# A change to a kernel

A Trainium2 kernel in raw Bass. Each change is traced through the code before it is run; then its result is given, and at the end why.

## The inputs

From the reference program:

~~~python
kernel_name = 'mk_seq_preln_d1_jaxref_r8_d7b363'
_drawn_inputs = setup_inputs
def setup_inputs(seed: int=0):
    np.random.seed(seed)
    _w = jnp.asarray
    def _L0_attn_setup():
        import jax, jax.numpy as jnp
        import numpy as np
        NUM_HEADS = 16
        DIM = 128
        key = jax.random.key(seed)
        kx, kwq, kbq, kwk, kbk = jax.random.split(key, 5)
        B, N, C = (2, 256, DIM)
        s = 1.0 / np.sqrt(C)
        return {'x': jax.random.normal(kx, (B, N, C), dtype=jnp.float32), 'Wq': jax.random.normal(kwq, (C, C), dtype=jnp.float32) * s, 'bq': jax.random.normal(kbq, (C,), dtype=jnp.float32) * 0.01, 'Wk': jax.random.normal(kwk, (C, C), dtype=jnp.float32) * s, 'bk': jax.random.normal(kbk, (C,), dtype=jnp.float32) * 0.01}
    _L0_attn_in = _L0_attn_setup()
    def _L0_ffn_setup():
        import jax, jax.numpy as jnp
        import numpy as np
        D_MODEL = 128
        N_EXPERTS = 8
        TOP_K = 2
        FFN_HIDDEN = 4 * D_MODEL
        key = jax.random.key(seed)
        ks = jax.random.split(key, 6)
        def xavier(k, shape):
            fan_in, fan_out = (shape[-2], shape[-1])
            lim = jnp.sqrt(6.0 / (fan_in + fan_out))
            return jax.random.uniform(k, shape, jnp.float32, -lim, lim)
        x = jax.random.normal(ks[0], (4, 256, D_MODEL), jnp.float32)
        w_gate = xavier(ks[1], (N_EXPERTS, D_MODEL))
        W1 = xavier(ks[2], (N_EXPERTS, D_MODEL, FFN_HIDDEN))
        b1 = jnp.zeros((N_EXPERTS, FFN_HIDDEN), jnp.float32)
        W2 = xavier(ks[3], (N_EXPERTS, FFN_HIDDEN, D_MODEL))
        b2 = jnp.zeros((N_EXPERTS, D_MODEL), jnp.float32)
        return {'x': x, 'w_gate': w_gate, 'W1': W1, 'b1': b1, 'W2': W2, 'b2': b2}
    _L0_ffn_in = _L0_ffn_setup()
    _d = {'L0_attn_x': _L0_attn_in['x'], 'L0_attn_Wq': _L0_attn_in['Wq'], 'L0_attn_bq': _L0_attn_in['bq'], 'L0_attn_Wk': _L0_attn_in['Wk'], 'L0_attn_bk': _L0_attn_in['bk'], 'L0_ffn_w_gate': _L0_ffn_in['w_gate'], 'L0_ffn_W1': _L0_ffn_in['W1'], 'L0_ffn_b1': _L0_ffn_in['b1'], 'L0_ffn_W2': _L0_ffn_in['W2'], 'L0_ffn_b2': _L0_ffn_in['b2']}
    _x0 = _d['L0_attn_x']
    _d['L0_attn_x'] = jax.random.normal(jax.random.fold_in(jax.random.key(seed), 1), (4, 512, 128), dtype=_x0.dtype)
    del _x0
    return _d
def setup_inputs(seed=0):
    import zlib
    import numpy as np
    out = dict(_drawn_inputs(seed))
    spreads = {'L0_ffn_b1': (0.0, 0.1), 'L0_ffn_b2': (0.0, 0.1)}
    factors = {'L0_attn_bq': 37.686, 'L0_attn_bk': 3.684}
    for name, (base, spread) in spreads.items():
        noise = np.random.default_rng([zlib.crc32(name.encode()), seed]).standard_normal(out[name].shape)
        drawn = base * np.exp(spread * noise) if base else spread * noise
        out[name] = jnp.asarray(drawn.astype(out[name].dtype))
    for name, factor in factors.items():
        out[name] = (out[name] * factor).astype(out[name].dtype)
    return out
~~~

## The kernel

This version passes the check below. Parts that the changes do not touch are left out, as marked.

~~~python
from contextlib import ExitStack
import numpy as np
import concourse.bass as bass
from concourse import mybir
ALU = mybir.AluOpType
ACT = mybir.ActivationFunctionType
AX = mybir.AxisListType
F32 = mybir.dt.float32
F16 = mybir.dt.float16
U32 = mybir.dt.uint32
I32 = mybir.dt.int32
P = 128
WSCALE = 64.0
EPS = 1e-5
def preln_attention_moe(nc, x, wq, bq, wk, bk, w_gate, W1, b1, W2, b2, out):
    B, N, C = x.shape
    H, Dh = 16, C // 16
    E, _, F = W1.shape
    T = N // P
    G = H // 4
# ... lines 21 to 24 left out
    NF = B // 2
    ROW = C + 2
    TOKS = 2 * N * 2
# ... lines 28 to 32 left out
    SCALE = float(C) ** -0.5
    assert C == P and Dh == 8 and N == 512
    with ExitStack() as ctx:
        def sb(name, shape, dt):
            return ctx.enter_context(nc.sbuf_tensor(name, shape, dt))
        def psum(name, shape, dt):
            return ctx.enter_context(nc.psum_tensor(name, shape, dt))
        def sem(name):
            return ctx.enter_context(nc.semaphore(name))
        xs = [nc.dram_tensor(f"xs{f}", [SLOTS_F, 2 * ROW], F16, kind="Internal").ap() for f in range(NF)]
        yt = [nc.dram_tensor(f"yt{f}", [TOKS + SLOTS_F, C], F32, kind="Internal").ap() for f in range(NF)]
        ident = sb("ident", [P, P], F32)
        ident16 = sb("ident16", [P, P], F16)
        iota8 = sb("iota8", [P, E], F32)
        neg_half = sb("neg_half", [P, T], F32)
        tri = sb("tri", [P, P], F16)
        ones = sb("ones", [P, P], F16)
        two = sb("two", [P, P], F16)
# ... lines 51 to 57 left out
        wpk = sb("wpk", [P, E, WB], F16)
        b2p = sb("b2p", [P, E, P], F16)
        wblk = sb("wblk", [P, RW, WB], F16)
# ... lines 61 to 71 left out
        xT = sb("xT", [P, N], F32)
        qkf = sb("qkf", [P, T, 2 * C], F32)
        q_aug = sb("q_aug", [P, 2, T, H, 32], F16)
        k_aug = sb("k_aug", [P, T, H, 32], F16)
        v_aug = sb("v_aug", [P, 2, T, H, 32], F32)
        qT0 = sb("qT0", [P, 2, G, N], F16)
        qT1 = sb("qT1", [P, 2, N], F16)
        kT = sb("kT", [P, G, N], F16)
        kTm = sb("kTm", [P, 2, G, 4, N], F16)
        probs = sb("probs", [P, 4, 2, N], F32)
        avs = sb("avs", [P, 2, N], F32)
        rden = sb("rden", [P, 2, T, 4], F32)
        att = sb("att", [P, T, C], F32)
        x1 = sb("x1", [P, B, T, C], F32)
        x2f = att[:, :, :].rearrange("p t c -> p (t c)")
        x2s32 = sb("x2s", [P, T, ROW], F32)
        x2s = x2s32[:, :, :].bitcast(F16)
# ... lines 89 to 95 left out
        wgt = sb("wgt", [P, B, T, 2], F32)
# ... lines 97 to 100 left out
        chosen = sb("chosen", [P, T, E], F16)
# ... lines 102 to 107 left out
        pos_f = sb("pos_f", [P, 2, T], F32)
        pos = sb("pos", [P, B, 2, T], U32)
        excess = sb("excess", [P, E], F32)
        tail_at = sb("tail_at", [P, E], F32)
        room = sb("room", [P, E], F32)
        ends = sb("ends", [P, 2, E], F32)
        jump = sb("jump", [P, E], F32)
        past = sb("past", [P, T, E], F32)
        upto = sb("upto", [P, NB, 2, E], F32)
        exp_s = sb("exp_s", [P, 2, NB], F32)
        exp_f = sb("exp_f", [P, NF, NB], F32)
        exp_i = sb("exp_i", [P, NF, NB + 1], I32)
        same = sb("same", [P, NF, NB], F32)
        dest = sb("dest", [P, NF, NB], U32)
        xg32 = sb("xg", [P, 4 * XR, ROW], F32)
        xg = xg32[:, :, :].bitcast(F16)
        xgT = sb("xgT", [P, 2, 4, 2, P], F16)
        grid_i = xgT[:, :, :, :, :].rearrange("p q j a n -> p (q j a n)").bitcast(I32)
        iota8i = grid_i[:, 0:E]
        thr_i = grid_i[:, E:5 * E].rearrange("p (e k) -> p e k", k=4)
        blk_i = grid_i[:, 5 * E:5 * E + NB * E].rearrange("p (j e) -> p j e", e=E)
        spare_i = grid_i[:, 5 * E + NB * E:5 * E + NB * E + NB]
        dest_i = grid_i[:, 480:480 + T]
        rows = grid_i[0:NROW, 512:512 + P].bitcast(F32)
        w1_flat = w1[:, :, :].rearrange("p e h -> p (e h)")
        hf = w1_flat[:, 0:HR * F].rearrange("p (r h) -> p r h", r=HR)
        ysb = w1_flat[:, HR * F:(HR + 3) * F].rearrange("p (q j c) -> p q j c", q=3, c=C)
# ... lines 135 to 149 stand in the diff
        s_wf = [sem("s_w1"), sem("s_w2")]
        s_bst = sem("s_bst")
        s_zero = sem("s_zero")
        s_fill = sem("s_fill")
        s_grid = sem("s_grid")
        s_wz = sem("s_wz")
        s_wfs = sem("s_wfs")
        s_wh = sem("s_wh")
        s_wl = sem("s_wl")
        s_b16 = sem("s_b16")
        s_bh = sem("s_bh")
        s_bl = sem("s_bl")
        x_in = [sem(f"x_in{b}") for b in range(B)]
        ln_ve = [sem("ln1_ve"), sem("ln2_ve")]
        ln_rstd = [sem("ln1_rstd"), sem("ln2_rstd")]
        ln_done = [sem("ln1_done"), sem("ln2_done")]
        misc_full = sem("misc_full")
        misc_free = sem("misc_free")
        xT_full = sem("xT_full")
        xT_done = sem("xT_done")
        qk_full = sem("qk_full")
        qk_done = sem("qk_done")
        aug_hi = sem("aug_hi")
        aug_lo = sem("aug_lo")
        s_aug0 = sem("s_aug0")
        s_aug_v = sem("s_aug_v")
        s_kTm = sem("s_kTm")
        kT_full = sem("kT_full")
        kT_done = sem("kT_done")
        qT_full = sem("qT_full")
        qT_done = sem("qT_done")
        km_in = [sem("km01_in"), sem("km23_in")]
        sm_full = sem("sm_full")
        sm_max = sem("sm_max")
        st_full = sem("st_full")
        exp_done = sem("exp_done")
        av_step = sem("av_step")
        av_done = sem("av_done")
        x1_done = sem("x1_done")
        x2hi_done = sem("x2hi_done")
        x2lo_done = sem("x2lo_done")
        chosen_done = sem("chosen_done")
        pos_done = sem("pos_done")
        ex_done = sem("ex_done")
        lg_shift = sem("lg_shift")
        gexp_done = sem("gexp_done")
        scat = sem("scat")
        xg_in = [sem(f"xg_in{r}") for r in range(XR)]
        dest_done = sem("dest_done")
        w_in = [sem(f"w_in{i}") for i in range(RW)]
        up_full = sem("up_full")
        b1_done = sem("b1_done")
        gelu_done = sem("gelu_done")
        down_done = sem("down_done")
        yev_done = sem("yev_done")
        y_sent = [[sem(f"y_sent{f}{r}") for r in range(3)] for f in range(NF)]
        yg_in = [sem(f"yg_in{b}") for b in range(B)]
        res_done = sem("res_done")
        out_dma = sem("out_dma")
# ... lines 209 to 215 stand in the diff
        WARM = 9
        W_SLOTS = (0, 1, 2, 7, 8, 9, 12, 13)
        def blocks_after(b):
            return range(NF * NB) if b == B - 1 else range(0)
        def steps(b):
            return NF * NB + LAG if b == B - 1 else 0
        def ring_sent(gq):
            return 16 * sum(group_len(k) for k in range(gq % 3, gq + 1, 3) if k // NQ == gq // NQ)
        def group_of(v):
            return NQ * (v // NB) + v % NB // 4
        def group_len(gq):
            return 4 if gq % NQ < NQ - 1 else NB - 4 * (NQ - 1)
        def group_first(gq):
            return NB * (gq // NQ) + 4 * (gq % NQ)
        def slots(b):
            return range(4 * G if b < B - 1 else 4 * G + 1)
        IN_SLOT = {
            0: {2: ("x", 1), 3: ("pr", 1, 0), 4: ("pr", 1, 1), 6: ("k", 1, 0), 7: ("out", 0, 0), 8: ("k", 1, 1),
                9: ("q", 1, 0), 10: ("q", 1, 1), 11: ("out", 0, 1), 14: ("out", 0, 2)},
        }
        for b in range(1, B):
            IN_SLOT[b] = {2: ("out", b - 1, 3), 5: ("x2", b - 1), 7: ("lg", b - 1), 10: ("rk", b - 1), 12: ("out", b, 0),
                          13: ("out", b, 1), 14: ("out", b, 2)}
            if b < B - 1:
                IN_SLOT[b].update({0: ("x", b + 1), 1: ("pr", b + 1, 0), 3: ("pr", b + 1, 1), 6: ("k", b + 1, 0),
                                   8: ("k", b + 1, 1), 9: ("q", b + 1, 0), 11: ("q", b + 1, 1)})
            else:
                IN_SLOT[b].update({15: ("xg", 0)})
        def qr_of_slot(b, s):
            if s in QR:
                return ("qr", b, QR.index(s))
            if b < B - 1 and s == 4 * G - 1:
# ... lines 248 to 261 left out
        for b in range(B):
# ... lines 263 to 265 left out
                misc_order += misc_of_step(b, i)
        misc_no = {job: n for n, job in enumerate(misc_order)}
        def sm_count_slot(b, s):
            return 5 if b == 0 and s < 4 else 4
        sm_slot, m_next = {}, LEAD
        for b in range(B):
            for s in slots(b):
                m_end = min(m_next + sm_count_slot(b, s), B * SM_N)
                sm_slot[b, s] = [divmod(m, SM_N) for m in range(m_next, m_end)]
                m_next = m_end
        assert m_next == B * SM_N
        block = ctx.enter_context(nc.Block())
        @block.sync
        def _(sp):
            sp.dma_start(xt[:, 0, :, :], x[0].rearrange("(t p) c -> p t c", p=P)).then_inc(x_in[0], 16)
            sp.dma_start(wqk[:, 0:C], wq).then_inc(s_w, 16)
            sp.dma_start(wqk[:, C:2 * C], wk).then_inc(s_w, 16)
            sp.dma_start(bqk[:, 0:C], bq.partition_broadcast(P)).then_inc(s_w, 16)
            sp.dma_start(bqk[:, C:2 * C], bk.partition_broadcast(P)).then_inc(s_w, 16)
            sp.dma_start(w1[:, :, :], W1.rearrange("e d h -> d e h")).then_inc(s_wf[0], 16)
            sp.dma_start(rows[0:E, :], w_gate).then_inc(s_rows, 16)
            sp.dma_start(rows[E:NROW, :], b1.rearrange("e (c h) -> (e c) h", h=P)).then_inc(s_rows, 16)
            for b in (1, 2):
                sp.dma_start(xt[:, b, :, :], x[b].rearrange("(t p) c -> p t c", p=P)).then_inc(x_in[b], 16)
            sp.dma_start(w2[:, :, :].rearrange("p e (c d) -> p e c d", c=HC),
                         W2.rearrange("e (c p) d -> p e c d", p=P)).then_inc(s_wf[1], 16)
            def spread_k(b, n):
# ... lines 293 to 299 stand in the diff
                else:
                    sp.wait_ge(misc_free, misc_no["k", b, n] + 1)
                gs = slice(2 * n, 2 * n + 2)
                for j in range(4):
                    sp.dma_start(kTm[32 * j:32 * j + 32, b % 2, gs, j, :], kT[32 * j:32 * j + 32, gs, :]).then_inc(km_in[n], 16)
            def load_slots(gq):
                f, q = gq // NQ, gq % NQ
                sp.wait_ge(scat, 16 * 8 * 2 * (f + 1))
                if gq >= XR:
                    sp.wait_ge(misc_full, misc_no["xg", gq - XR] + 1)
                    sp.wait_ge(dest_done, gq - XR + 1)
                js = slice(4 * q, 4 * q + group_len(gq))
                sp.dma_start(xg[:, 4 * (gq % XR):4 * (gq % XR) + group_len(gq), :],
                             xs[f].rearrange("(j p) c -> p j c", p=P)[:, js, :]).then_inc(xg_in[gq % XR], 16)
            def fetch_weights(v):
                f, j = v // NB, v % NB
                if v == 0:
                    sp.wait_ge(s_wl, E)
                    sp.wait_ge(s_bl, 1)
                    sp.wait_ge(s_bh, 2)
                if j == 0:
                    sp.wait_ge(ex_done, f + 1)
                if v >= RW:
                    sp.wait_ge(b1_done, v - RW + 1)
                e = sp.value_load(exp_i[0:1, f, j:j + 1], min_val=0, max_val=E - 1)
                sp.dma_start(wblk[:, v % RW, :].bitcast(U32),
                             wpk[:, bass.ds(e, 1), :].bitcast(U32).rearrange("p a w -> p (a w)")).then_inc(w_in[v % RW], 16)
            def load_results(b):
                f = b // 2
                for r in range(3):
                    sp.wait_ge(y_sent[f][r], ring_sent(NQ * f + 3 + r))
                rows_b = slice(2 * N * (b % 2), 2 * N * (b % 2) + 2 * N)
                sp.dma_start(yg[:, b, :, :, :], yt[f][rows_b, :].rearrange("(t p r) c -> p t r c", p=P, r=2)).then_inc(yg_in[b], 16)
            def store_out(b):
                sp.wait_ge(res_done, b + 1)
                sp.dma_start(out[b].rearrange("(t p) c -> p t c", p=P), x1[:, b, :, :]).then_inc(out_dma, 16)
            for n in range(2):
                spread_k(0, n)
            for r0 in (0, 32):
                sp.dma_start(bst[r0:r0 + 1, :, :], b2.unsqueeze(0)).then_inc(s_bst, 16)
            sp.wait_ge(s_zero, 1)
            for f in range(NF):
                for j0 in range(0, NB, 8):
                    js = slice(j0, min(j0 + 8, NB))
                    sp.dma_start(xs[f].rearrange("(j p) c -> p j c", p=P)[:, js, :], xg[:, 0:js.stop - j0, :]).then_inc(s_fill, 16)
            for b in range(B):
                if b == 1:
                    sp.wait_ge(x1_done, G)
                    sp.dma_start(xt[:, 0, :, :], x[3].rearrange("(t p) c -> p t c", p=P)).then_inc(x_in[3], 16)
                if b < B - 1:
# ... lines 350 to 355 left out
            for v in blocks_after(B - 1):
                if v + RW in blocks_after(B - 1):
# ... lines 358 to 371 left out
            sp.wait_ge(out_dma, 16 * B)
        @block.gpsimd
        def _(pool):
# ... lines 375 to 400 left out
            pool.memset(kTm[:, 0, :, :, :], 0.0).then_inc(s_kTm, 1)
# ... lines 402 to 419 left out
            pool.memset(kTm[:, 1, :, :, :], 0.0).then_inc(s_kTm, 1)
            def lo_part(b, n):
                pool.wait_ge(aug_hi, 5 * b + 2 * n + 1)
                qb = q_aug[:, b % 2, :, :, :]
                dst, hi, c0 = [(k_aug[:, :, :, 16:24], k_aug[:, :, :, 0:8], C), (qb[:, :, :, 8:16], qb[:, :, :, 0:8], 0)][n]
                pool.tensor_tensor(dst, qkf[:, :, c0:c0 + C].rearrange("p t (h d) -> p t h d", d=Dh), hi,
# ... lines 426 to 472 left out
            for b in range(1, B):
                add_out(b - 1, 3)
                inv_sqrt(b - 1, 1)
                if b < B - 1:
# ... lines 477 to 480 left out
                if b < B - 1:
                    lo_part(b + 1, 1)
                if b == 1:
                    inv_sqrt(3, 0)
                scatter_all(b - 1)
                for g in range(3):
                    add_out(b, g)
            add_out(3, 3)
            inv_sqrt(3, 1)
            rest_x2(3)
            scatter_all(3)
            for gq in range(NF * NQ):
                send_results(gq)
        @block.scalar
        def _(act):
            qv = qkf[:, :, 0:C].rearrange("p t (h d) -> p t h d", d=Dh)
            kv = qkf[:, :, C:2 * C].rearrange("p t (h d) -> p t h d", d=Dh)
            def hi_part(b, n):
                if b == 0:
                    act.wait_ge(qk_done, 2)
                else:
                    act.wait_ge(misc_free, misc_no["pr", b, 1] + 1)
                if b == 0 and n < 4:
                    act.wait_ge(s_aug0, 3)
                if b == 0 and n == 4:
                    act.wait_ge(s_aug_v, 1)
                qb, vb = q_aug[:, b % 2, :, :, :], v_aug[:, b % 2, :, :, :]
                dst, src = [(k_aug[:, :, :, 0:8], kv), (k_aug[:, :, :, 8:16], kv), (qb[:, :, :, 0:8], qv),
                            (qb[:, :, :, 16:24], qv), (vb[:, :, :, 0:8], kv)][n]
# ... lines 510 to 516 stand in the diff
                act.wait_ge(km_in[n], 64 * b)
                act.activation(kT[:, 2 * n:2 * n + 2, :].rearrange("p g n -> p (g n)"), MISC16,
                               ACT.Copy).then_inc(misc_free, 1)
            def take_xT(b):
                act.wait_ge(misc_full, misc_no["x", b] + 1)
                act.activation(xT[:, :], MISC[:, :], ACT.Copy).then_inc(misc_free, 1)
            def take_qT(b, n):
                act.wait_ge(misc_full, misc_no["q", b, n] + 1)
                act.activation(qT0[:, b % 2, 2 * n:2 * n + 2, :].rearrange("p g n -> p (g n)"), MISC16,
                               ACT.Copy).then_inc(misc_free, 1)
            def ln_apply(b, ln):
                act.wait_ge(ln_rstd[ln], b + 1)
                if ln == 1 and b >= 1:
                    act.wait_ge(x2lo_done, b)
                    act.wait_ge(x2hi_done, b)
                src = x1[:, b, :, :] if ln else xt[:, b % 3, :, :]
                for t in range(T):
                    act.activation(xn[:, ln, t, :], src[:, t, :], ACT.Identity, scale=rstd[:, ln, t:t + 1],
                                   bias=shift[:, ln, t:t + 1]).then_inc(ln_done[ln], 1)
            def take_qr(b, g):
                act.wait_ge(misc_full, misc_no["qr", b, g] + 1)
                act.activation(qT1[:, g % 2, :], MISC16[:, 0:N], ACT.Copy).then_inc(misc_free, 1)
            for n in range(4):
                hi_part(0, n)
            for n in range(2):
                first_kT(n)
            hi_part(0, 4)
            act.wait_ge(misc_full, misc_no["rows",] + 1)
            act.activation(cols[:, :], MISC[:, 0:E], ACT.Copy).then_inc(s_bh, 1)
            act.activation(b1_all, MISC[:, E:NROW].rearrange("p (e c) -> p e c", c=HC), ACT.Copy, scale=WSCALE).then_inc(misc_free, 1)
# ... lines 547 to 552 left out
            def gelu(v):
# ... lines 554 to 556 left out
                act.activation(hf[:, v % HR, :], hb[:, v % 2, :], ACT.Gelu, scale=1.0 / WSCALE).then_inc(gelu_done, 1)
            def take_y(gq):
# ... lines 559 to 562 left out
                act.activation(ysb[:, gq % 3, 0:n, :].rearrange("p j c -> p (j c)"), Y[gq % 2][:, 0:P * n],
                               ACT.Copy).then_inc(yev_done, 1)
            def gate_exp(b):
                act.wait_ge(lg_shift, b + 1)
                act.activation(gexp[:, :, :], lsh[:, :, :], ACT.Exp).then_inc(gexp_done, 1)
# ... lines 568 to 584 left out
            def split_w1(e):
                act.wait_ge(s_wf[0], 16)
                act.activation(w1[:, e, :], w1[:, e, :], ACT.Copy, scale=WSCALE).then_inc(s_wfs, 1)
                act.wait_ge(s_wfs, e + 1)
                act.activation(wpk[:, e, 0:F], w1[:, e, :], ACT.Copy).then_inc(s_wh, 1)
            def split_bias(k):
                if k == 0:
                    act.wait_ge(s_bst, 32)
                    act.wait_ge(s_wz, 1)
                    act.activation(bst[32:33, :, :], bst[32:33, :, :], ACT.Copy, scale=WSCALE).then_inc(s_wfs, 1)
                if k == 1:
                    act.wait_ge(s_wfs, E + 1)
                    act.activation(bst16[32:33, :, :], bst[32:33, :, :], ACT.Copy).then_inc(s_b16, 1)
                if k == 2:
                    act.activation(b2p[0:1, :, :], bst[0:1, :, :], ACT.Copy, scale=WSCALE).then_inc(s_bh, 1)
            def empty_misc(job):
                if job[0] == "x":
                    take_xT(job[1])
                if job[0] == "q":
                    take_qT(job[1], job[2])
                if job[0] == "k":
                    take_kT(job[1], job[2])
                if job[0] == "qr":
                    take_qr(job[1], job[2])
                if job[0] == "xg":
                    take_xg(job[1])
                if job[0] == "x2":
                    take_x2(job[1])
                if job[0] == "lg":
                    take_logits(job[1])
                if job[0] == "rk":
                    take_ranks(job[1])
# ... lines 617 to 634 stand in the diff
                        for n in ((0, 1), (2, 3), (4,))[s - (5 if b == 0 else 4)]:
                            hi_part(b + 1, n)
                    if b == 0 and s == 1:
                        ln_apply(1, 0)
                    if b <= 1 and s == 8:
                        ln_apply(b + 2, 0)
                    if b >= 1 and s == 4:
                        ln_apply(b - 1, 1)
                    if b == 0 and s in W_SLOTS:
                        split_w1(W_SLOTS.index(s))
                    if b == 0 and s >= 14:
                        split_bias(s - 14)
                    if b == 1 and s == 0:
                        split_bias(2)
                    if b >= 1 and s == 11:
                        gate_exp(b - 1)
                    if s % 4 == 0 and G * b + s // 4 >= 1:
                        take_av(G * b + s // 4 - 1)
                for i in range(steps(b)):
                    for v in todo[i:i + 1]:
                        gelu(v)
                    for job in misc_of_step(b, i):
                        empty_misc(job)
                    if i == 2:
                        ln_apply(b, 1)
                    if i == 6:
                        gate_exp(b)
                    for v in todo[i - LAG - 1:i - LAG] if i > LAG else []:
                        if v + 1 == group_first(group_of(v)) + group_len(group_of(v)):
                            take_y(group_of(v))
                for v in todo[steps(b) - LAG - 1:] if b else []:
                    if v + 1 == group_first(group_of(v)) + group_len(group_of(v)):
                        take_y(group_of(v))
        @block.vector
        def _(dve):
            chain = [0]
            def link(ins):
                chain[0] += 1
                ins.then_inc(dve_chain, 1)
                dve.wait_ge(dve_chain, chain[0])
            def ln_stats(ln, src):
                for t in range(T):
                    last = dve.bn_stats(stats[:, ln, t, :], src[:, t, :])
                link(last)
            def ln_aggregate(ln):
                for t in range(T):
                    last = dve.bn_aggr(mv[:, ln, t, :], stats[:, ln, t, :])
                link(last)
                dve.tensor_scalar(minus[:, ln, :], mv[:, ln, :, 0], -1.0, None, ALU.mult)
                dve.tensor_scalar(ve[:, ln, :], mv[:, ln, :, 1], EPS, None, ALU.add).then_inc(ln_ve[ln], 1)
            def first_apply():
                dve.wait_ge(ln_rstd[0], 1)
                for t in range(T):
                    dve.tensor_scalar(xn[:, 0, t, :], xt[:, 0, t, :], mv[:, 0, t, 0:1], rstd[:, 0, t:t + 1],
# ... lines 689 to 695 stand in the diff
                dve.wait_ge(aug_hi, 5 * b)
                dve.wait_ge(aug_lo, 2 * b)
                dve.tensor_tensor(qkf[:, 2 * n:2 * n + 2, :], MISC[:, :].rearrange("p (t c) -> p t c", t=2),
                                  bqk[:, :].unsqueeze(1).broadcast_to([P, 2, 2 * C]), ALU.add).then_inc(misc_free, 1)
            def first_lo_part(n):
                dve.wait_ge(aug_hi, 2 * n + 1)
                qb = q_aug[:, 0, :, :, :]
                dst, hi, c0 = [(k_aug[:, :, :, 16:24], k_aug[:, :, :, 0:8], C), (qb[:, :, :, 8:16], qb[:, :, :, 0:8], 0)][n]
                dve.tensor_tensor(dst, qkf[:, :, c0:c0 + C].rearrange("p t (h d) -> p t h d", d=Dh), hi,
# ... lines 705 to 723 stand in the diff
                link(dve.reciprocal(rden[:, g % 2, :, :], ot[:, :, :, 8]))
                cols_g = slice(32 * g, 32 * g + 32)
                dve.tensor_tensor(att[:, :, cols_g].rearrange("p t (j d) -> p t j d", d=Dh),
                                  ot[:, :, :, 0:8],
                                  rden[:, g % 2, :, :].unsqueeze(3).broadcast_to([P, T, 4, Dh]),
                                  ALU.mult).then_inc(misc_free, 1)
            def per_tile(a, n):
                return a.unsqueeze(2).broadcast_to([P, T, n])
            def top_values(b):
                dve.wait_ge(misc_free, misc_no["lg", b] + 1)
                for t in range(T):
                    last = dve.max(top[:, t, :], lgs[:, t, :])
                link(last)
            def top_experts():
                for t in range(T):
                    last = dve.max_index(topi[:, t, :], top[:, t, :], lgs[:, t, :])
                link(last)
            def name_top(b):
                dve.wait_ge(x2hi_done, b + 1)
                link(dve.tensor_copy(topf[:, :, :], topi[:, :, 0:2]))
                address(b)
            def choose(b):
                for r in range(2):
                    last = dve.tensor_tensor(pickd[:, r, :, :], iota8[:, :].unsqueeze(1).broadcast_to([P, T, E]),
                                             per_tile(topf[:, :, r], E), ALU.is_equal)
                link(last)
                dve.tensor_tensor(chosen[:, :, :], pickd[:, 0, :, :], pickd[:, 1, :, :], ALU.max).then_inc(chosen_done, 1)
# ... lines 751 to 753 left out
            def address(b):
                dve.tensor_scalar(x2s32[:, :, C], dest0[:, :], float(2 * N * (b % 2)), None, ALU.add)
                dve.tensor_copy(x2s32[:, :, C + 1], topf[:, :, 0])
            def count_new(b):
# ... lines 758 to 763 left out
                link(dve.tensor_reduce(nblk[:, 0, E:2 * E], over[:, :, :], AX.X, ALU.add))
# ... lines 765 to 791 left out
            def place(b):
# ... lines 793 to 795 left out
                link(dve.tensor_reduce(pos_f[:, :, :], pos_p[:, :, :, :], AX.X, ALU.add))
# ... lines 797 to 802 left out
            def name_blocks(f):
                link(dve.tensor_reduce(exp_s[:, 0, :], upto[:, :, :, :].rearrange("p j h e -> p j (h e)"), AX.X, ALU.add))
# ... lines 805 to 815 left out
            def gate_weights(b):
                dve.wait_ge(gexp_done, b + 1)
                link(dve.tensor_reduce(gsum[:, :], gexp[:, :, :], AX.X, ALU.add))
# ... lines 819 to 821 left out
            def add_b1(v):
# ... lines 823 to 825 left out
                dve.tensor_tensor(hb[:, v % 2, :].rearrange("p (c n) -> p c n", c=HC),
                                  UP[v % 2].rearrange("p (c n) -> p c n", c=HC),
# ... lines 828 to 839 left out
            def empty_misc(job):
                if job[0] == "pr":
# ... lines 842 to 847 left out
            def second_stats(b):
                dve.wait_ge(x1_done, G * (b + 1))
# ... lines 850 to 893 left out
            dve.memset(q_aug[:, 0, :, :, :].rearrange("p t h r -> p (t h r)").bitcast(U32), 0).then_inc(s_aug0, 1)
# ... lines 895 to 907 left out
            for m in range(0, LEAD, 2):
                first_row_max(m)
            for b in range(B):
                todo = blocks_after(b)
                for s in slots(b):
# ... lines 913 to 923 left out
                    if b == 0 and s == 3:
                        dve.memset(q_aug[:, 1, :, :, :].rearrange("p t h r -> p (t h r)").bitcast(U32), 0).then_inc(s_aug0, 1)
                    if b == 0 and s == 7:
                        read_grid()
                    if b == B - 1 and s == 15:
# ... lines 929 to 965 left out
        def _(pe):
            def turn_x(b, dst):
                for t in range(T):
                    pe.wait_ge(ln_done[0], T * b + t + 1)
                    last = pe.transpose(dst[:, P * t:P * t + P], xn[:, 0, t, :], ident[:, :])
                return last
            def project(t, dst):
                return pe.matmul(dst[:, 256 * (t % 2):256 * (t % 2) + 256], xT[:, P * t:P * t + P], wqk[:, :],
                                 start=True, stop=True)
            def turn_k(b, n, dst):
                pe.wait_ge(aug_hi, 5 * b + 2)
                pe.wait_ge(aug_lo, 2 * b + 1)
                for g in (2 * n, 2 * n + 1):
                    for t in range(T):
                        last = pe.transpose(dst[:, N * (g % 2) + P * t:N * (g % 2) + P * t + P],
                                            k_aug[:, t, 4 * g:4 * g + 4, :].rearrange("p h r -> p (h r)"), ident16[:, :])
                return last
            def turn_q(b, n, dst):
                pe.wait_ge(aug_hi, 5 * b + 4)
                pe.wait_ge(aug_lo, 2 * b + 2)
                for g in (2 * n, 2 * n + 1):
                    for t in range(T):
                        last = pe.transpose(dst[:, N * (g % 2) + P * t:N * (g % 2) + P * t + P],
                                            q_aug[:, b % 2, t, 4 * g:4 * g + 4, :].rearrange("p h r -> p (h r)"), ident16[:, :])
                return last
            def score_max(b, m):
                if m % 32 == 0 or (b == 0 and m == LEAD):
                    pe.wait_ge(km_in[m // 32], 64 * (b + 1))
                if b == 0 and m == LEAD:
# ... lines 995 to 1016 stand in the diff
                for t in range(T):
                    last = pe.transpose(MISC16[:, P * t:P * t + P],
                                        q_aug[:, b % 2, t, 4 * g:4 * g + 4, :].rearrange("p h r -> p (h r)"), ident16[:, :])
# ... lines 1020 to 1040 stand in the diff
                last.then_inc(av_step, 1)
            def turn_out(b, g):
                pe.wait_ge(av_done, G * b + g + 1)
                for t in range(T):
                    last = pe.transpose(MISC[:, P * t:P * t + P], avs[:, g % 2, P * t:P * t + P], ident[:, :])
                return last
            def turn_xg(gq):
                pe.wait_ge(xg_in[gq % XR], 16 * (gq // XR + 1))
                for j in range(group_len(gq)):
                    for a in range(2):
                        last = pe.transpose(MISC16[:, P * (2 * j + a):P * (2 * j + a) + P],
                                            xg[:, 4 * (gq % XR) + j, P * a:P * a + P], ident16[:, :])
                return last
            def turn_x2(b):
                for t in range(T):
                    pe.wait_ge(ln_done[1], T * b + t + 1)
                    last = pe.transpose(MISC[:, P * t:P * t + P], xn[:, 1, t, :], ident[:, :])
                return last
            def logits(b):
                pe.wait_ge(misc_free, misc_no["x2", b] + 1)
                for t in range(T):
                    last = pe.matmul(MISC[:, E * t:E * t + E], x2f[:, P * t:P * t + P], cols[:, :], start=True, stop=True)
                return last
            expert = {}
            def pick_expert(v):
                f, j = v // NB, v % NB
                if j == 0:
                    pe.wait_ge(ex_done, f + 1)
                expert[v] = pe.value_load(exp_i[0:1, f, j:j + 1], min_val=0, max_val=E - 1)
            def up(v):
# ... lines 1071 to 1076 left out
                dst, wb = UP[v % 2], wblk[:, v % RW, :]
# ... lines 1078 to 1084 left out
            def down(v):
# ... lines 1086 to 1090 left out
                dst = Y[gq % 2][:, P * j:P * j + P]
# ... lines 1092 to 1108 left out
            def fill_misc(job):
# ... lines 1110 to 1112 left out
                if job[0] == "pr":
                    pe.wait_ge(misc_free, misc_no["x", job[1]] + 1)
                    project(2 * job[2], MISC)
                    last = project(2 * job[2] + 1, MISC)
                if job[0] == "k":
                    last = turn_k(job[1], job[2], MISC16)
                if job[0] == "q":
                    last = turn_q(job[1], job[2], MISC16)
                if job[0] == "qr":
                    last = turn_qr(job[1], job[2])
                if job[0] == "out":
                    last = turn_out(job[1], job[2])
                if job[0] == "xg":
                    last = turn_xg(job[1])
                if job[0] == "x2":
                    last = turn_x2(job[1])
                if job[0] == "lg":
                    last = logits(job[1])
                if job[0] == "rk":
                    last = rank_tokens(job[1])
                last.then_inc(misc_full, 1)
            pe.wait_ge(s_const, 3)
            pe.wait_ge(s_aug0, 1)
            for _ in range(WARM):
                pe.matmul(AV[:, :], ident16[:, :], q_aug[:, 0, 0, :, :].rearrange("p h r -> p (h r)"), start=True, stop=True)
            turn_x(0, SM[0]).then_inc(xT_full, 1)
            pe.wait_ge(s_w, 64)
            pe.wait_ge(xT_done, 1)
            for n in range(2):
# ... lines 1142 to 1150 stand in the diff
                first_score_max(m)
            fill_misc(("qr", 0, 0))
            for b in range(B):
                for s in slots(b):
                    sm = sm_slot[b, s]
                    for bb, m in sm[0:1]:
                        score_max(bb, m)
                    if s < 4 * G:
                        score_pair(b, s, 0)
                    for bb, m in sm[1:2]:
                        score_max(bb, m)
                    if s < 4 * G:
                        score_pair(b, s, 1)
                    for bb, m in sm[2:3]:
                        score_max(bb, m)
                    for job in misc_of_slot(b, s):
                        if job[0] != "qr":
                            fill_misc(job)
                    if s >= 1 or b >= 1:
                        values(4 * G * b + s - 1)
                    if qr_of_slot(b, s) is not None:
                        fill_misc(qr_of_slot(b, s))
                    for bb, m in sm[3:]:
# ... lines 1174 to 1180 stand in the diff
                    for v in todo[i:i + 1]:
                        up(v)
                    for job in misc_of_step(b, i):
                        fill_misc(job)
                    if i >= LAG:
                        for v in todo[i - LAG:i - LAG + 1]:
                            down(v)
_INS = ["L0_attn_x", "L0_attn_Wq", "L0_attn_bq", "L0_attn_Wk", "L0_attn_bk",
        "L0_ffn_w_gate", "L0_ffn_W1", "L0_ffn_b1", "L0_ffn_W2", "L0_ffn_b2"]
def kernel(**inputs):
    import concourse.bacc as bacc
    from concourse.bass_utils import run_bass_kernel_spmd
    nc = bacc.Bacc("TRN2", target_bir_lowering=False, num_devices=1)
    arrays, args = {}, []
    for name in _INS:
        a = np.ascontiguousarray(inputs[name])
        arrays[name] = a
        args.append(nc.dram_tensor(name, a.shape, mybir.dt.from_np(a.dtype), kind="ExternalInput").ap())
    args.append(nc.dram_tensor("out", inputs["L0_attn_x"].shape, F32, kind="ExternalOutput").ap())
    preln_attention_moe(nc, *args)
    r = run_bass_kernel_spmd(nc, [arrays], core_ids=[0])
    return r.results[0]["out"]
~~~

## The check

Each version is built for the chip and then run in the instruction-level simulator with its race detector on. The run must end, and the outputs must be finite and agree with the reference within bounds. A version can fail by a data race, a semaphore race, a deadlock, NaN or inf, wrong values, a read of memory that it has not written, or a refusal by the build. The simulator fills memory that was never written with NaN and refuses most reads of bytes that still belong to an earlier tile. The race detector takes semaphore waits and drains, with what follows from them, as order. Queue order serves between TensorE's matmuls and transposes, except in the row-tile case below; on another engine it does not order a compute instruction's write after an earlier compute instruction's read, whatever the distance. It also counts as data races, when nothing orders them, two engines on one PSUM bank and 32-partition quadrant, reads included; two matmuls from different row tiles of one tiling mode into one bank and quadrant; and two Pool instructions in which different Q7 cores both read or both write the same 16 partitions, the cores being counted from each operand's start partition. A wait on an engine's compute instruction covers its earlier compute instructions. Most reads of SBUF or PSUM bytes last written under another tensor's name are refused, padding included.

## Change 1, to the kernel above

~~~diff
--- before.py
+++ after.py
@@ -135,15 +135,16 @@
         hb = w1_flat[:, (HR + 3) * F:(HR + 5) * F].rearrange("p (r h) -> p r h", r=2)
         b1_all = wpk[:, :, 2 * F:WB].bitcast(F32)
         yg = probs[:, :, :, :].rearrange("p a i n -> p (a i n)").rearrange("p (b t r c) -> p b t r c", b=B, t=T, r=2)
-        SM = [psum(f"SM{i}", [P, N], F32) for i in range(2)]
-        ST = psum("ST", [P, 2, 2, N], F32)
+        SS = psum("SS", [P, 6, N], F32)
+        ST = [SS[:, i, :] for i in range(3)]
+        SM = [SS[:, 3 + i, :] for i in range(3)]
         AV = psum("AV", [P, N], F32)
         MISC = psum("MISC", [P, N], F32)
         MISC16 = MISC[:, :].bitcast(F16)
-        SM16 = [s[:, :].bitcast(F16) for s in SM]
-        ST16 = [ST[:, 1, i, :].bitcast(F16) for i in range(2)]
-        UP = [ST[:, 0, i, :] for i in range(2)]
-        Y = [ST[:, 1, i, :] for i in range(2)]
+        K16 = [SS[:, 3 + i, :].bitcast(F16) for i in range(2)]
+        Q16 = [SS[:, i, :].bitcast(F16) for i in (2, 5)]
+        UP = ST[0:2]
+        Y = SM[0:2]
         s_const = sem("s_const")
         s_w = sem("s_w")
         s_rows = sem("s_rows")
@@ -209,7 +210,7 @@
         dve_chain = sem("dve_chain")
         pool_chain = sem("pool_chain")
         SM_N = 4 * H
-        PAIRS = G * 4 * 2
+        HEADS = G * 4 * 4
         LAG = 2
         LEAD = 16
         QR = [-1, 3, 7, 11]
@@ -293,7 +294,7 @@
                 if b <= 1:
                     sp.wait_ge(s_kTm, b + 1)
                 else:
-                    sp.wait_ge(exp_done, PAIRS * (b - 1))
+                    sp.wait_ge(exp_done, HEADS * (b - 1))
                     sp.wait_ge(sm_max, SM_N * (b - 1))
                 if b == 0:
                     sp.wait_ge(kT_done, n + 1)
@@ -510,7 +511,7 @@
                 act.activation(dst, src, ACT.Copy).then_inc(aug_hi, 1)
             def first_kT(n):
                 act.wait_ge(kT_full, n + 1)
-                act.activation(kT[:, 2 * n:2 * n + 2, :].rearrange("p g n -> p (g n)"), SM16[n],
+                act.activation(kT[:, 2 * n:2 * n + 2, :].rearrange("p g n -> p (g n)"), K16[n],
                                ACT.Copy).then_inc(kT_done, 1)
             def take_kT(b, n):
                 act.wait_ge(misc_full, misc_no["k", b, n] + 1)
@@ -617,18 +618,18 @@
             def take_av(gg):
                 act.wait_ge(av_step, 4 * (gg + 1))
                 act.activation(avs[:, gg % 2, :], AV[:, :], ACT.Copy).then_inc(av_done, 1)
-            def weights(b, s, pr):
-                n = PAIRS * b + 2 * s + pr
+            def weights(b, s, j):
+                n = HEADS * b + 4 * s + j
                 act.wait_ge(st_full, n + 1)
-                if n >= 4:
-                    act.wait_ge(av_step, (n - 4) // 2 + 1)
-                act.activation(probs[:, n % 4, :, :], ST[:, n % 2, :, :], ACT.Exp, scale=SCALE).then_inc(exp_done, 1)
+                if n >= 8:
+                    act.wait_ge(av_step, (n - 8) // 4 + 1)
+                act.activation(probs[:, n // 2 % 4, n % 2, :], ST[n % 3], ACT.Exp, scale=SCALE).then_inc(exp_done, 1)
             for b in range(B):
                 todo = blocks_after(b)
                 for s in slots(b):
                     if s < 4 * G:
-                        weights(b, s, 0)
-                        weights(b, s, 1)
+                        for j in range(4):
+                            weights(b, s, j)
                     for job in misc_of_slot(b, s):
                         empty_misc(job)
                     if b == 0 and s in (5, 6, 7) or b in (1, 2) and s in (4, 5, 6):
@@ -689,7 +690,7 @@
                                       ALU.subtract, ALU.mult).then_inc(ln_done[0], 1)
             def first_add_bias(n):
                 dve.wait_ge(qk_full, n + 1)
-                dve.tensor_tensor(qkf[:, 2 * n:2 * n + 2, :], SM[n][:, :].rearrange("p (t c) -> p t c", t=2),
+                dve.tensor_tensor(qkf[:, 2 * n:2 * n + 2, :], SM[n].rearrange("p (t c) -> p t c", t=2),
                                   bqk[:, :].unsqueeze(1).broadcast_to([P, 2, 2 * C]), ALU.add).then_inc(qk_done, 1)
             def add_bias(b, n):
                 dve.wait_ge(misc_full, misc_no["pr", b, n] + 1)
@@ -705,19 +706,19 @@
                                   ALU.subtract).then_inc(aug_lo, 1)
             def first_qT(n):
                 dve.wait_ge(qT_full, n + 1)
-                dve.tensor_copy(qT0[:, 0, 2 * n:2 * n + 2, :].rearrange("p g n -> p (g n)"), ST16[n]).then_inc(qT_done, 1)
+                dve.tensor_copy(qT0[:, 0, 2 * n:2 * n + 2, :].rearrange("p g n -> p (g n)"), Q16[n]).then_inc(qT_done, 1)
             def row_max(b, m):
                 dve.wait_ge(sm_full, SM_N * b + m + 1)
-                dve.tensor_reduce(q_aug[:, b % 2, m % 4, m // 4, 24:25], SM[m % 2][:, :], AX.X, ALU.max,
+                dve.tensor_reduce(q_aug[:, b % 2, m % 4, m // 4, 24:25], SM[(SM_N * b + m) % 3], AX.X, ALU.max,
                                   negate=True).then_inc(sm_max, 1)
             def first_row_max(m):
                 dve.wait_ge(sm_full, m + 2)
                 t = m % 4
-                dve.tensor_reduce(q_aug[:, 0, t:t + 2, m // 4, 24], ST[:, m // 2 % 2, :, :], AX.X, ALU.max,
+                dve.tensor_reduce(q_aug[:, 0, t:t + 2, m // 4, 24], SS[:, m % 6:m % 6 + 2, :], AX.X, ALU.max,
                                   negate=True).then_inc(sm_max, 2)
             def first_xT():
                 dve.wait_ge(xT_full, 1)
-                dve.tensor_copy(xT[:, :], SM[0][:, :]).then_inc(xT_done, 1)
+                dve.tensor_copy(xT[:, :], SM[0]).then_inc(xT_done, 1)
             def take_out(b, g):
                 dve.wait_ge(misc_full, misc_no["out", b, g] + 1)
                 ot = MISC[:, :].rearrange("p (t j r) -> p t j r", t=T, r=32)
@@ -995,22 +996,22 @@
                     pe.wait_ge(qT_done, 2)
                 if b >= 1 and m % 32 == 0:
                     pe.wait_ge(misc_free, misc_no["q", b, m // 32] + 1)
-                if SM_N * b + m >= LEAD + 2:
-                    pe.wait_ge(sm_max, SM_N * b + m - 1)
+                pe.wait_ge(sm_max, SM_N * b + m - 2)
                 h = m // 4
-                pe.matmul(SM[m % 2][:, :], qT0[:, b % 2, h // 4, P * (m % 4):P * (m % 4) + P], kTm[:, b % 2, h // 4, h % 4, :],
+                pe.matmul(SM[(SM_N * b + m) % 3], qT0[:, b % 2, h // 4, P * (m % 4):P * (m % 4) + P], kTm[:, b % 2, h // 4, h % 4, :],
                           start=True, stop=True).then_inc(sm_full, 1)
             def first_score_max(m):
                 if m == 0:
                     pe.wait_ge(kT_done, 1)
                     pe.wait_ge(qT_done, 1)
-                if m == 2:
+                if m == 4:
+                    pe.wait_ge(kT_done, 2)
                     pe.wait_ge(qT_done, 2)
-                if m >= 4:
-                    pe.wait_ge(sm_max, m - 2)
+                if m >= 6:
+                    pe.wait_ge(sm_max, m - 4)
                 rows_h = slice(32 * (m // 4), 32 * (m // 4) + 32)
                 for t in (m % 4, m % 4 + 1):
-                    pe.matmul(ST[:, m // 2 % 2, t % 2, :], qT0[rows_h, 0, 0, P * t:P * t + P], kT[rows_h, 0, :],
+                    pe.matmul(SS[:, m % 6 + t - m % 4, :], qT0[rows_h, 0, 0, P * t:P * t + P], kT[rows_h, 0, :],
                               start=True, stop=True).then_inc(sm_full, 1)
             def turn_qr(b, g):
                 pe.wait_ge(sm_max, SM_N * b + 16 * (g + 1))
@@ -1020,21 +1021,20 @@
                 return last
             def score_pair(b, s, pr):
                 g, c = s // 4, s % 4
-                n = PAIRS * b + 2 * s + pr
-                if n >= 2:
-                    pe.wait_ge(exp_done, n - 1)
                 if c == 0:
                     pe.wait_ge(misc_free, misc_no["qr", b, g] + 1)
                 for k in (2 * pr, 2 * pr + 1):
-                    mm = pe.matmul(ST[:, n % 2, k % 2, :], kTm[:, b % 2, g, k, P * c:P * c + P], qT1[:, g % 2, :],
-                                   start=True, stop=True)
-                mm.then_inc(st_full, 1)
+                    n = HEADS * b + 4 * s + k
+                    if n >= 3:
+                        pe.wait_ge(exp_done, n - 2)
+                    pe.matmul(ST[n % 3], kTm[:, b % 2, g, k, P * c:P * c + P], qT1[:, g % 2, :],
+                              start=True, stop=True).then_inc(st_full, 1)
             def values(u):
                 b, s = divmod(u, 4 * G)
                 g, c = s // 4, s % 4
                 if c == 0 and u >= 4:
                     pe.wait_ge(av_done, u // 4)
-                pe.wait_ge(exp_done, 2 * u + 2)
+                pe.wait_ge(exp_done, 4 * u + 4)
                 for j in range(4):
                     last = pe.matmul(AV[32 * j:32 * j + 32, :], v_aug[:, b % 2, c, 4 * g + j, :],
                                      probs[:, (2 * u + j // 2) % 4, j % 2, :], start=(c == 0), stop=(c == T - 1))
@@ -1142,9 +1142,9 @@
                 project(2 * n, SM[n])
                 project(2 * n + 1, SM[n]).then_inc(qk_full, 1)
             for n in range(2):
-                turn_k(0, n, SM16[n]).then_inc(kT_full, 1)
+                turn_k(0, n, K16[n]).then_inc(kT_full, 1)
             for n in range(2):
-                turn_q(0, n, ST16[n]).then_inc(qT_full, 1)
+                turn_q(0, n, Q16[n]).then_inc(qT_full, 1)
             pe.wait_ge(s_rows, 32)
             pe.transpose(MISC[:, 0:NROW], rows[:, :], ident[0:NROW, 0:NROW]).then_inc(misc_full, 1)
             for m in range(0, LEAD, 2):
@@ -1174,7 +1174,7 @@
                         score_max(bb, m)
                 todo = blocks_after(b)
                 if b == B - 1:
-                    pe.wait_ge(exp_done, PAIRS * B)
+                    pe.wait_ge(exp_done, HEADS * B)
                 for i in range(steps(b)):
                     for v in todo[i:i + 1]:
                         pick_expert(v)
~~~

### Trace

1. Hunks in order.
- PSUM: `SS` [P, 6, N] replaces `SM` and `ST`. `ST` is SS banks 0,1,2 and `SM` banks 3,4,5. `K16` is 3,4, `Q16` is 2,5, `UP` is 0,1, `Y` is 3,4.
- `PAIRS` (32) becomes `HEADS` (64).
- `spread_k`: exp_done threshold in heads.
- `first_kT`: reads `K16[n]`.
- `weights`: one head per instruction, `ST[n % 3]`, `probs[:, n // 2 % 4, n % 2, :]`.
- `first_add_bias`, `first_qT`, `row_max`, `first_row_max`, `first_xT`: new views.
- `score_max`, `first_score_max`: three SM banks, six SS banks, new sm_max, kT_done and qT_done waits.
- `score_pair`, `values`: per-head st_full and exp_done.
- Prologue destinations, and the final exp_done wait.

2. Space and shapes. Each N-wide fp32 row is 2 KiB, one bank. SS takes 6, AV 1, MISC 1: 8 of 8, as 2 + 4 + 2 did before. Every matmul writes one row of SS, so it stays in one bank. `SM[n]` is now an access pattern; `dst[:, ...]` in `turn_x` and `project`, `UP[v % 2].rearrange` and `Y[gq % 2][:, 0:P * n]` all apply to a [P, N] pattern. `ST[0:2]` is a list slice. These operands are legal for their engines.

3. Prologue on banks 3 and 4. `turn_x(0, SM[0])` writes bank 3; `first_xT` reads it; PE waits `xT_done, 1` before projecting into banks 3 and 4. `first_add_bias` reads both and raises qk_done to 2. `turn_k` writes K16 in the same banks. Could it overtake the bias read? It waits `aug_hi >= 2`, and `hi_part(0, ·)` waits `qk_done, 2`. Closed. `turn_q` writes banks 2 and 5, which no earlier instruction used, so it needs no bank wait; its operands are covered by aug_hi 4 and aug_lo 2.

4. `first_score_max`, m = 0,2,...,14. Index `m % 6 + t - m % 4` gives banks 0-1, 2-3, 4-5, 0-1, 2-3, 4-5, 0-1, 2-3. The DVE slice `m % 6:m % 6 + 2` gives the same pairs.
- m=0: fresh banks. It waits kT_done 1 and qT_done 1.
- m=2: bank 2 held Q16[0], bank 3 held K16[0]. Were both read? The two waits at m=0 cover exactly those copies.
- m=4: bank 4 held K16[1], bank 5 Q16[1]. `kT_done, 2` and `qT_done, 2` close both.
- m=6: `sm_max >= 2`, so the reduce for m=0 is done. m=8 waits 4 (m=2 done), m=10 waits 6, m=12 waits 8, m=14 waits 10 (m=8 done).
The row tile changes with m // 4, and different row tiles of one tiling mode may not write one bank and quadrant with nothing ordering them. Each reuse of a bank is three pairs later behind a DVE reduce of the old result, so the row tiles 0 and 1 at m=0 and m=6 are ordered. No collision is left here.

5. Does the new kT_done 2 wait create a cycle? ACT issues hi_part 0 to 3, then first_kT(0) and (1). `first_kT(1)` needs only kT_full 2, which PE raises before `turn_q`. No cycle. `first_row_max` waits sm_full m + 2, met by that pair's two increments.

6. Handover to `score_max`. `turn_qr(0, 0)` precedes it and waits sm_max 16, so all first reduces are done: banks 0 to 5 are all free. M=16 goes to 16 % 3 = 1, bank 4; M=17 to bank 5; M=18 to bank 3. In general M reuses the bank of M-3, whose reduce brings sm_max to M-2: exactly `SM_N * b + m - 2`. For M=100 (b=1, m=36), bank 3 + 1 is written after sm_max 98. M=255 writes bank 3 after 253. DVE reads `(SM_N * b + m) % 3` at sm_full M + 1, the same bank. Using m alone would slip at an image change since 64 is no multiple of 3, but both sides use the global index. Removing the `>= LEAD + 2` guard gives only a threshold of 14 or more, already met.

7. Score heads. n = 64b + 4s + k. n=0,1,2 use banks 0,1,2, last reduced at m=12 and m=14 and covered by sm_max 16. n=3 waits exp_done 1; bank n % 3 was read by exp n-3, whose completion gives n-2. Middle n=100: wait 98, bank 1, earlier head 97. Last n=255: wait 253, bank 0, head 252. ACT waits st_full n + 1, one increment per head. Closed.

8. probs. Writer slot is (n // 2) % 4, n % 2, period 8. Reader `values(u)` takes (2u + j // 2) % 4, j % 2; for n = 4u + j that is the same slot. It waits exp_done 4u + 4. For n=8 ACT waits av_step 1, so values(0) has read slot 0. For n=255: (247)//4 + 1 = 62, covering values(61), the reader of head 247. Closed.

9. Deadlock from the finer ring. Previously slot s, pair 1 needed only the exponentials of slot s-1: exp_done 2s in pairs. Now k=3 waits exp_done 4s + 1, so ACT must have left its end-of-slot work of slot s-1. Does any of that work need PE instructions behind these heads? ACT's exp of head 4s needs av_step s-1 within an image, that is values(s-2), issued by PE in slot s-1. ACT's `empty_misc` of slot s-1 needs fills of slot s-1, including the qr fill after values; all precede slot s. `take_av` at slot 4 needs av_step 4, values(3), issued in PE slot 4, before the heads of slot 5. At s=0 of b=1, values(15) follows the heads, but exp 64 needs only av_step 15, values(14), issued in slot 15. `hi_part(b + 1, ...)` follows the pr empties by a slot.

10. The same question for `ln_apply(b - 1, 1)` at slot 4 and `gate_exp(b - 1)` at slot 11, which depend on DVE and Pool. The DVE slot schedule is left out. A cycle would need the DVE half placed a slot later than its ACT consumer; no printed line shows that, and PE's x2 fill at slot 5 already depends on ln_done from ACT slot 4. Printed lines show no cycle, with this residue open.

11. `spread_k` for b=2 waits exp_done 64 and sm_max 64: all readers of kTm[:, 0] from image 0. For b=3, 128 and 128. These equal the old counts doubled for exp_done. Increments reach 256, as sm_max already does.

12. Expert phase. PE waits exp_done 256 before UP writes banks 0 and 1. Y now sits in banks 3 and 4, last read by row_max, which exp_done alone does not name. `turn_qr(3, 3)` waits sm_max 192 + 64 = 256, and it precedes the phase on PE: LEAD 16, 68 in image 0, 64 in each of images 1 and 2 leaves 44, eleven slots, and the fill is at slot 11. Closed. yg over probs is loaded after y_sent, which follows `down`, after all values.

13. Forecast: each bank reuse has an exact wait and all counts agree. The riskiest access is the `first_score_max` write at m=2 into banks 2 and 3, closed by the `kT_done, 1` and `qT_done, 1` waits at m=0; next is Y in banks 3 and 4, closed by `turn_qr`'s sm_max 256. The remaining doubt is the tighter PE-on-ACT coupling against unseen DVE placement. The version is expected to pass.

Verdict before the run: it passes the check (chance of passing: 86 in 100).

### Result

The version passed the check.

## Why change 1 passed

A near version failed with a data race:

~~~text
PsumBankConflict: PSUM bank conflict (core 0): DVE READ(SS) and the earlier PE WRITE(SS) both use PSUM bank 3, partitions 0-31, and nothing orders them: the earlier instruction is PE instruction #255 and engine DVE is only synchronized with PE instructions through #254.
Prior Instruction I-4361 :  PE Matmult wait:S[sm_max]>=62 out=[dt.float32@SS_set+1536:[[3072, 128], [1, 512]]] in=[dt.float16@kTm_set+8192:[[16384, 128], [1, 512]], dt.float16@qT0_set+2048:[[4096, 128], [1, 128]]] start_tensor_calc=True stop_tensor_calc=True tile_size=(128, 128) tile_position=(0, 0)  update:S[sm_full]++1
[cut]
~~~

From that version to this one:

~~~diff
--- before.py
+++ after.py
@@ -710,5 +710,5 @@
             def row_max(b, m):
                 dve.wait_ge(sm_full, SM_N * b + m + 1)
-                dve.tensor_reduce(q_aug[:, b % 2, m % 4, m // 4, 24:25], SM[m % 3], AX.X, ALU.max,
+                dve.tensor_reduce(q_aug[:, b % 2, m % 4, m // 4, 24:25], SM[(SM_N * b + m) % 3], AX.X, ALU.max,
                                   negate=True).then_inc(sm_max, 1)
             def first_row_max(m):
@@ -999,5 +999,5 @@
                 pe.wait_ge(sm_max, SM_N * b + m - 2)
                 h = m // 4
-                pe.matmul(SM[m % 3], qT0[:, b % 2, h // 4, P * (m % 4):P * (m % 4) + P], kTm[:, b % 2, h // 4, h % 4, :],
+                pe.matmul(SM[(SM_N * b + m) % 3], qT0[:, b % 2, h // 4, P * (m % 4):P * (m % 4) + P], kTm[:, b % 2, h // 4, h % 4, :],
                           start=True, stop=True).then_inc(sm_full, 1)
             def first_score_max(m):
~~~

The fragile place is the image boundary in the three-bank `SM` ring. `score_max` waits `sm_max, SM_N * b + m - 2`, which proves that the reduce of global index M-3 is done. That covers a bank reuse only if the index modulo 3 runs on across images. `SM[(SM_N * b + m) % 3]`, in both `score_max` and `row_max`, does this: M=64 goes to SS bank 4, last used by M=61, and sm_max 62 covers M=61.

The near version used `m % 3`. 64 is not a multiple of 3, so m=63 of image 0 and m=0 of image 1 both fell in SS bank 3. The message shows this matmul: wait 62, output at element 1536 (three banks of 512), `kTm_set+8192` and `qT0_set+2048`, the image-1 halves. DVE was synchronized only through PE #254, likely the M=63 matmul, and its read of bank 3 is likely the M=63 reduce; PE #255 is M=64. Wait 62 leaves the reduces of M=62 and M=63 open.

The rule is the checker's and the Trainium skill's PSUM page: two engines on one bank and quadrant need an order, reads included.

On a chip. No chip run of this version is shown, and a pass in the simulator leaves that open.

The trace in hindsight. The forecast was right. Step 6 decided it: it matched the reuse of bank M-3 to the wait M-2, and said that "Using m alone would slip at an image change since 64 is no multiple of 3", which is the near version's fault. Recounted: 16 + 68 + 64 + 64 leaves 44 of 256 score maxima for eleven slots. Steps 9 and 10 left a cycle through the unprinted DVE slot schedule open; the passing run settles that for this build in the simulator. Step 13 ranked the m=2 write into banks 2 and 3 as riskiest; its closing waits hold, though the run that failed broke at the boundary of step 6.

To carry over. When a ring's depth changes from one that divides the per-image count to one that does not (here 2 to 3, with 64 per image), check that writer and reader index it by the same global count as the wait, and work the first reuse after the image boundary by hand.
